# A change to a kernel

A Trainium2 kernel in raw Bass. Each change is traced through the code before it is run; then its result is given, and at the end why.

## The inputs

The reference program's inputs, by name, type and shape:

~~~text
L0_attn_x: float32 [4, 512, 128]
L0_attn_w_qkv: float32 [128, 384]
L0_attn_w_proj: float32 [128, 128]
L0_ffn_Wg: float32 [8, 128, 128]
L0_ffn_Wu: float32 [8, 128, 128]
L0_ffn_Wd: float32 [8, 128, 128]
L0_ffn_Wr: float32 [128, 8]
L0_ffn_temperature: float32 [1]
L1_attn_Wq: float32 [128, 128]
L1_attn_bq: float32 [128]
L1_attn_Wk: float32 [128, 128]
L1_attn_bk: float32 [128]
L1_attn_Wv: float32 [128, 128]
L1_attn_bv: float32 [128]
L1_attn_Wo: float32 [128, 128]
L1_attn_bo: float32 [128]
L1_ffn_router_w: float32 [32, 128]
L1_ffn_router_bias: float32 [32]
L1_ffn_gate_w: float32 [32, 128, 128]
L1_ffn_up_w: float32 [32, 128, 128]
L1_ffn_down_w: float32 [32, 128, 128]
L1_ffn_sgate_w: float32 [512, 128]
L1_ffn_sup_w: float32 [512, 128]
L1_ffn_sdown_w: float32 [128, 512]
~~~

## The kernel

This version passes the check below. Parts that the changes do not touch are left out, as marked.

~~~python
import math
from contextlib import ExitStack
import numpy as np
import concourse.bass as bass
from concourse import mybir
F32 = mybir.dt.float32
F32R = mybir.dt.float32r
U32 = mybir.dt.uint32
I32 = mybir.dt.int32
ALU = mybir.AluOpType
ACT = mybir.ActivationFunctionType
AX = mybir.AxisListType.X
P = 128
class Signal:
    def __init__(self, sem, step=1):
        self.sem, self.step, self.base = sem, step, 0
        self.inc = sem, step
    def __call__(self, n):
        return self.sem, self.base + n * self.step
    def ends(self, n):
        self.base += n * self.step
def build(nc, a, out):
    B, S, D = a["x"].shape
    T = B * S
    NT = T // P
    TB = S // P
    GW = 4 * P
    NG = T // GW
    PE, DVE, SCL, POOL, SP = nc.tensor, nc.vector, nc.scalar, nc.gpsimd, nc.sync
    with ExitStack() as ctx:
        def sb(name, shape, dt=F32, scope=ctx):
            return scope.enter_context(nc.sbuf_tensor(name, shape, dt))
        def signal(name, step=1):
            return Signal(ctx.enter_context(nc.semaphore(name)), step)
        banks = ctx.enter_context(nc.psum_tensor("banks", [P, 8, 512], F32))
        bank = [banks[:, n, :] for n in range(8)]
        x = sb("x", [P, NT, D])
        ROW = D + 12
        rows_x = sb("rows_x", [P, NT, ROW])
        xn = rows_x[:, :, 0:D]
        xnT = sb("xnT", [P, T])
        ident = sb("ident", [P, P])
        ident2 = sb("ident2", [P, 64])
        headmask = sb("headmask", [P, 16])
        blockones = sb("blockones", [P, P])
        iota_e = sb("iota_e", [P, 32])
        mhalf = sb("mhalf", [P, NT])
        ones, before = sb("ones", [P, P]), sb("before", [P, P])
        upto = sb("upto", [32, 64])
        steps64, full64 = sb("steps64", [32, 32]), sb("full64", [32, 32])
        own2, own64, row64, spare = sb("own2", [P, 2]), sb("own64", [P, 2]), sb("row64", [P, 1]), sb("spare", [P, P])
        zeros = sb("zeros", [P, ROW])
# ... lines 53 to 58 stand in the diff
        pool_const, dve_const = signal("pool_const"), signal("dve_const")
        n_small = [0]
        CENTER, LOWER, UPPER = 1.0 / math.e, 0.5 - math.log(4.0 / 3.0), 0.5
        xr = a["x"].rearrange("b (t p) d -> p (b t) d", p=P)
        def load_x(g):
            SP.dma_start(x[:, 4 * g:4 * g + 4, :], xr[:, 4 * g:4 * g + 4, :]).then_inc(*x_loaded[g].inc)
        load_x(0)
        load_x(1)
        def load_small(name, shape, src):
            t = sb(name, shape)
            SCL.dma_start(t[:], src).then_inc(*small_loaded.inc)
            n_small[0] += 1
            return t
        Wr0, temp = sb("Wr0", [D, 8]), sb("temp", [P, 1])
        SCL.dma_start(Wr0[:, :], a["Wr"]).then_inc(*route_loaded.inc)
        SCL.dma_start(temp[:, :], a["temp"].rearrange("(o a) -> o a", o=1).broadcast_to([P, 1])).then_inc(*route_loaded.inc)
        wqkv = load_small("wqkv", [D, 3 * D], a["wqkv"])
        wproj = load_small("wproj", [D, D], a["wproj"])
        Wr1 = load_small("Wr1", [D, 32], a["WrT"])
        rbias = load_small("rbias", [P, 32], a["rbias"].rearrange("(o a) -> o a", o=1).broadcast_to([P, 32]))
        wq1, wk1, wv1, wo1 = (load_small(n, [D, D], a[n]) for n in ("Wq", "Wk", "Wv", "Wo"))
        bq1, bk1, bv1 = (load_small(n, [D, 1], a[n].rearrange("(d o) -> d o", o=1)) for n in ("bq", "bk", "bv"))
        bo1 = load_small("bo", [P, D], a["bo"].rearrange("(o d) -> o d", o=1).broadcast_to([P, D]))
        smalls = small_loaded(n_small[0])
        def constants():
            POOL.memset(ident[:, :], 0.0).then_inc(*pool_const.inc)
            POOL.memset(ident2[:, :], 0.0).then_inc(*pool_const.inc)
            POOL.memset(headmask[:, :], 1.0).then_inc(*pool_const.inc)
            POOL.iota(iota_e[:, :], pattern=[[1, 32]], base=0, channel_multiplier=0,
                      allow_small_or_imprecise_dtypes=True).then_inc(*pool_const.inc)
            POOL.memset(ones[:, :], 1.0).then_inc(*pool_const.inc)
            POOL.memset(zeros[:, :], 0.0).then_inc(*pool_const.inc)
            POOL.iota(steps64[:, :], pattern=[[64, 32]], base=0, channel_multiplier=0,
                      allow_small_or_imprecise_dtypes=True).then_inc(*pool_const.inc)
            POOL.iota(full64[:, :], pattern=[[64, 32]], base=63, channel_multiplier=0,
                      allow_small_or_imprecise_dtypes=True).then_inc(*pool_const.inc)
            POOL.iota(own2[:, :], pattern=[[1, 2]], base=0, channel_multiplier=2,
                      allow_small_or_imprecise_dtypes=True).then_inc(*pool_const.inc)
            POOL.iota(spare[:, :], pattern=[[P, P]], base=4 * T, channel_multiplier=1,
                      allow_small_or_imprecise_dtypes=True).then_inc(*pool_const.inc)
            POOL.iota(rows_x[:, :, D + 4:D + 8], pattern=[[4 * P, NT], [1, 4]], base=0, channel_multiplier=4,
                      allow_small_or_imprecise_dtypes=True).then_inc(*pool_const.inc)
            POOL.wait_ge(*pool_const(11))
            POOL.affine_select(out=ident[:, :], in_=ident[:, :], compare_op=ALU.not_equal, fill=1.0,
                               base=0, pattern=[[-1, P]], channel_multiplier=1).then_inc(*pool_const.inc)
            for n, base in enumerate((0, -64)):
                POOL.affine_select(out=ident2[:, :], in_=ident2[:, :], compare_op=ALU.not_equal, fill=1.0,
                                   base=base, pattern=[[-1, 64]], channel_multiplier=1).then_inc(*pool_const.inc)
                POOL.wait_ge(*pool_const(13 + n))
            POOL.affine_select(out=headmask[:, :], in_=headmask[:, :], compare_op=ALU.is_ge, fill=0.0,
                               base=0, pattern=[[-8, 16]], channel_multiplier=1).then_inc(*pool_const.inc)
            POOL.wait_ge(*pool_const(15))
            POOL.affine_select(out=headmask[:, :], in_=headmask[:, :], compare_op=ALU.is_ge, fill=0.0,
                               base=7, pattern=[[8, 16]], channel_multiplier=-1).then_inc(*pool_const.inc)
            POOL.memset(mhalf[:, :], -0.5).then_inc(*pool_const.inc)
            POOL.affine_select(out=before[:, :], in_=ones[:, :], compare_op=ALU.is_ge, fill=0.0,
                               base=-1, pattern=[[1, P]], channel_multiplier=-1).then_inc(*pool_const.inc)
            POOL.wait_ge(*pool_const(18))
            for n in range(2):
                POOL.affine_select(out=upto[:, 32 * n:32 * n + 32], in_=ones[0:32, 0:32], compare_op=ALU.is_ge, fill=0.0,
                                   base=-n, pattern=[[1, 32]], channel_multiplier=-1).then_inc(*pool_const.inc)
                POOL.wait_ge(*pool_const(19 + n))
            DVE.memset(blockones[0:64, 0:64], 1.0).then_inc(*dve_const.inc)
            DVE.memset(blockones[0:64, 64:P], 0.0).then_inc(*dve_const.inc)
            DVE.memset(blockones[64:P, 0:64], 0.0).then_inc(*dve_const.inc)
            DVE.memset(blockones[64:P, 64:P], 1.0).then_inc(*dve_const.inc)
            DVE.memset(off_center[:, :], 0.5 - CENTER).then_inc(*dve_const.inc)
            DVE.wait_ge(*pool_const(9))
            DVE.tensor_scalar(row64[:, :], own2[:, 0:1], 0.5, None, ALU.mult).then_inc(*dve_const.inc)
            DVE.wait_ge(*dve_const(6))
            DVE.tensor_scalar(row64[64:P, :], row64[64:P, :], -64.0, None, ALU.add).then_inc(*dve_const.inc)
            DVE.tensor_scalar(own64[:, :], own2[:, :], 64.0, None, ALU.mult).then_inc(*dve_const.inc)
            for engine in (PE, SCL, DVE, POOL, SP):
                engine.wait_ge(*pool_const(20))
                engine.wait_ge(*dve_const(8))
        dve_chain, pool_chain = signal("dve_chain"), signal("pool_chain")
        links = {"dve": 0, "pool": 0}
        def DV(instruction):
            instruction.then_inc(*dve_chain.inc)
            links["dve"] += 1
            DVE.wait_ge(*dve_chain(links["dve"]))
        def PO(instruction):
            instruction.then_inc(*pool_chain.inc)
            links["pool"] += 1
            POOL.wait_ge(*pool_chain(links["pool"]))
        def keep_busy(n, b):
            for _ in range(n):
                PE.matmul(b[:, 0:3 * D], ident[:, :], wqkv[:, :], start=True, stop=True)
        def keep_warm(n, b):
            for _ in range(n):
                PE.matmul(b[:, 0:P], ident[:, :], ident[:, :], start=True, stop=True)
# ... lines 150 to 156 stand in the diff
                ts = range(4 * g, 4 * g + 4)
                DVE.wait_ge(*ready)
                for t in ts:
                    last = DVE.bn_stats(out=stats[:, t, :], in_=x[:, t, :])
                DV(last)
# ... lines 162 to 174 stand in the diff
                    last = DVE.tensor_scalar(xn[:, t, :], x[:, t, :], mv[:, t, 0:1], rstd[:, t:t + 1], ALU.subtract, ALU.mult)
                last.then_inc(*xn_ready.inc)
            def transposes(self, g, meanwhile=0, b=6):
                if self.turn[g]:
                    PE.wait_ge(*xT_ready(self.turn[g]))
                keep_busy(meanwhile, bank[6])
                PE.wait_ge(*xn_ready(self.turn[g] + 1))
                for t in range(4):
                    last = PE.transpose(bank[b][:, t * P:(t + 1) * P], xn[:, 4 * g + t, :], ident[:, :])
                last.then_inc(*xT_transposed.inc)
            def copy(self, g, b=6):
                SCL.wait_ge(*self.transposed(g))
                SCL.copy(xnT[:, g * GW:(g + 1) * GW], bank[b][:, :]).then_inc(*xT_ready.inc)
            def transposed(self, g):
# ... lines 189 to 195 stand in the diff
                self.w = sb(f"w{name}", [P, 3, P], F32, scope)
                self.high, self.low = (sb(f"w_{n}{name}", [P, 2, P], F32R, scope) for n in ("high", "low"))
        kept = [Expert(f"{n}") for n in range(4)]
        sg = [sb(f"sg{p}", [P, GW]) for p in range(2)]
        hT = [sb(f"hT{p}", [P, GW]) for p in range(2)]
        wtab = sb("wtab", [P, NT, 32])
        x_high_ready, x_low_ready = signal("x_high_ready"), signal("x_low_ready")
        expert_loaded = [signal(f"expert_loaded{n}", 16) for n in range(2)]
        w_high_ready, w_low_ready = signal("w_high_ready"), signal("w_low_ready")
        scaled_done, wtab_ready, sorted_low_ready = signal("scaled_done"), signal("wtab_ready"), signal("sorted_low_ready")
        gate_done, up_done, down_done = signal("gate_done"), signal("up_done"), signal("down_done")
        silu_done, hidden_done, added = signal("silu_done"), signal("hidden_done"), signal("added")
        logits_done = signal("logits_done")
        route_exp_in, route_exp_done = signal("route_exp_in"), signal("route_exp_done")
        r_home = sb("r_home", [P, 4, NT, 32])
        r = {n: r_home[:, i, :, :] for i, n in enumerate("abcd")}
        top = sb("top", [P, NT, 8])
        topi = sb("topi", [P, NT, 8], U32)
        topf = sb("topf", [P, NT, 8])
        red = {n: sb(f"red_{n}", [P, NT]) for n in ("a", "b", "c", "d")}
        class FFN0:
            E = 8
            PARTS = ((0, 1), (1, 2), (2, NG))
            @staticmethod
            def logits(g, norm):
                PE.wait_ge(*norm.ready(g))
                if g in (1, 2):
                    PE.wait_ge(*route_exp_in(g))
                for t in range(4 * g, 4 * g + 4):
                    last = PE.matmul(bank[7][:, 256 + t * 8:264 + t * 8], xnT[:, t * P:(t + 1) * P], Wr0[:, :], start=True, stop=True)
                last.then_inc(*logits_done.inc)
            @staticmethod
            def scalar_route(n):
                lo, hi = FFN0.PARTS[n]
                z, fb = (r[k][:, 4 * lo:4 * hi, 0:8] for k in "ad")
                SCL.wait_ge(*route_exp_in(n + 1))
                SCL.activation(z, z, ACT.Tanh, scale=0.5).then_inc(*route_exp_done.inc)
                SCL.wait_ge(*route_exp_done(3 * n + 1))
                SCL.activation(fb, z, ACT.Abs, scale=0.5, bias=off_center[:, 0:1]).then_inc(*route_exp_done.inc)
                SCL.wait_ge(*route_exp_done(3 * n + 2))
                SCL.activation(fb, fb, ACT.Tanh, scale=-1.0 / 0.6).then_inc(*route_exp_done.inc)
            @staticmethod
            def route(n):
                lo, hi = FFN0.PARTS[n]
                ids, N = slice(4 * lo, 4 * hi), 4 * (hi - lo)
                z, spot, w, fb = (r[k][:, ids, 0:8] for k in "abcd")
                total, none = (red[k][:, ids] for k in "ab")
                def all8(ap2):
                    return ap2.unsqueeze(2).broadcast_to([P, N, 8])
                DVE.wait_ge(*logits_done(hi))
                DVE.tensor_scalar(z, bank[7][:, 256 + 32 * lo:256 + 32 * hi].rearrange("p (t e) -> p t e", e=8), temp[:, 0:1], None,
                                  ALU.mult).then_inc(*route_exp_in.inc)
                yield "read"
                DVE.wait_ge(*route_exp_done(3 * n + 3))
                DV(DVE.tensor_scalar(w, fb, -1.0, 1.0, ALU.mult, ALU.add))
                DVE.reciprocal(w, w)
                DV(DVE.tensor_scalar(spot, z, 2.0 * LOWER - 1.0, None, ALU.is_ge))
                DV(DVE.scalar_tensor_tensor(out=fb, in0=fb, scalar=1.0, in1=w, op0=ALU.add, op1=ALU.mult))
                yield "powers"
                DVE.scalar_tensor_tensor(out=z, in0=z, scalar=2.0 * UPPER - 1.0, in1=spot, op0=ALU.is_le, op1=ALU.mult)
                DV(DVE.tensor_tensor(w, fb, fb, ALU.mult))
                DV(DVE.tensor_tensor(w, w, fb, ALU.mult))
                DV(DVE.tensor_tensor(w, w, z, ALU.mult))
                yield "cubes"
                DV(DVE.tensor_reduce(out=total, in_=w, axis=AX, op=ALU.add))
                DVE.tensor_scalar(none, total, 1e-8, None, ALU.is_lt)
                for t in range(4 * lo, 4 * hi):
                    last = DVE.max(out=top[:, t, :], in_=r["d"][:, t, 0:8])
                DV(last)
                yield "zone"
                for t in range(4 * lo, 4 * hi):
                    last = DVE.max_index(out=topi[:, t, :], in_max=top[:, t, :], in_values=r["d"][:, t, 0:8])
                DV(last)
                DV(DVE.tensor_copy(topf[:, ids, 0:2], topi[:, ids, 0:2]))
                yield "best"
                io = iota_e[:, 0:8].unsqueeze(1).broadcast_to([P, N, 8])
                DVE.tensor_tensor(z, io, all8(topf[:, ids, 0]), ALU.is_equal)
                DV(DVE.tensor_tensor(spot, io, all8(topf[:, ids, 1]), ALU.is_equal))
                DV(DVE.tensor_tensor(z, z, spot, ALU.add))
                DV(DVE.tensor_tensor(z, z, all8(none), ALU.mult))
# ... lines 276 to 301 left out
        class Routed:
            loaded = signal("routed_loaded", 16)
            w, scratch = sb("routed_w", [P, NE, 3 * P]), sb("routed_scratch", [P, 64 * P])
# ... lines 305 to 336 left out
        class Sorted:
            def __init__(self, name, scope, norm, splits, steps, ins, outs, following, output=None):
                def own_sb(n, shape, dt=F32):
                    return sb(f"{n}_{name}", shape, dt, scope)
                self.own_sb, self.scope, self.norm, self.following, self.output = own_sb, scope, norm, following, output
                self.splits, self.first, self.steps, self.ins, self.outs = splits, steps, steps + 4 * SHARED, ins, outs
                self.now = steps + 2 * SHARED
                self.so_far = own_sb("so_far", [P, NG + 1, NE])
                self.place, self.row_of = own_sb("place", [P, 4 * TOPK]), own_sb("row_of", [P, NG, 4 * TOPK], U32)
                self.taken, self.sums, self.start = own_sb("taken", [P, 2 * NE]), own_sb("sums", [P, 3, 2 * NE]), own_sb("start", [P, 3, NE])
                self.column, self.tiles_of, self.taken_row = own_sb("column", [32, 16]), own_sb("tiles_of", [32, 3, 32]), own_sb("taken_row", [P, NE])
                self.spread32 = product[0:32, :, :].rearrange("p t e -> p (t e)")[:, 0:4 * P].rearrange("p (c j) -> p c j", j=P)
                self.chosen, self.rows_of = own_sb("chosen", [P, NE]), own_sb("rows_of", [P, NE])
                self.within, self.opened = own_sb("within", [P, 2, 3, NE]), own_sb("opened", [P, 2, 3, NE])
                self.found, self.facts = own_sb("found", [P, 2, 3, 3, NE]), own_sb("facts", [P, 2, 4])
                self.power, self.whole = own_sb("power", [P, 4, TOPK]), own_sb("whole", [P, 4, TOPK])
                self.table = own_sb("table", [1, 2, 2, PAIRS_OF_TILES], I32)
                self.expert_at, self.spare_at, self.valid = (own_sb(n, [P, PAIRS_OF_TILES]) for n in ("expert_at", "spare_at", "valid"))
            VECTOR = ("variance", "normalised", "scores", "top", "hot", "counted", "weights", "rows")
            SOON = dict(variance=0, normalised=1, transposes=2, copy=3, logits=3, split=4, scores=4, top=4, hot=5, counted=5,
# ... lines 357 to 367 left out
            def pool_dispatch(self, g, power_ahead_of):
                POOL.wait_ge(*rows_ready(g + 1))
                for i in range(4 * TOPK):
                    if i in power_ahead_of:
                        self.norm.power(power_ahead_of[i])
                    POOL.indirect_dma_start(sorted_rows, bass.IndirectOffsetOnAxis(self.row_of[:, g, i:i + 1], 0),
                                            rows_x[:, 4 * g + i // TOPK, :], None).then_inc(*dispatched_of[g].inc)
            def vector_group(self, g, updated):
                ts, ids = range(4 * g, 4 * g + 4), slice(4 * g, 4 * g + 4)
                self.norm.statistics(g, updated[g])
                yield "variance"
# ... lines 379 to 422 left out
                DVE.scalar_tensor_tensor(out=self.row_of[:, g, :].rearrange("p (t n) -> p t n", n=TOPK), in0=experts, scalar=float(T),
# ... lines 424 to 456 left out
            def vector_first_table(self):
# ... lines 458 to 464 left out
                DVE.memset(self.facts[:, :, 2:3], float(ROWS))
# ... lines 466 to 477 left out
                DV(DVE.tensor_scalar(taken[:, :], sums[:, 1, :], float(FIRST_TILES), None, ALU.min))
# ... lines 479 to 511 left out
            def vector_facts(self, facts_of_tile, V):
# ... lines 513 to 532 left out
                DV(DVE.scalar_tensor_tensor(out=facts[:, :, 3], in0=facts[:, :, 1], scalar=-float(ROWS), in1=own64[:, :], op0=ALU.mult, op1=ALU.add))
                last = DVE.scalar_tensor_tensor(out=facts[:, :, 1], in0=facts[:, :, 0], scalar=float(T), in1=facts[:, :, 3], op0=ALU.mult, op1=ALU.add)
# ... lines 535 to 1011 left out
        def ffn0(updated, outer, norm, srt=None, following=None):
# ... lines 1013 to 1016 left out
            ys = [sb(f"ys{p}_{name}", [P, GW], F32, inner) for p in range(2)]
# ... lines 1018 to 1058 left out
            def pool_engine():
# ... lines 1060 to 1087 left out
                if srt:
                    POOL.wait_ge(*zeroed(NE))
                    for g, power_ahead_of in enumerate(({6: 1}, {4: 2}, {3: 3}, {})):
                        srt.pool_dispatch(g, power_ahead_of)
# ... lines 1092 to 1142 left out
            def vector_engine():
# ... lines 1144 to 1178 left out
                for s in range(now):
# ... lines 1180 to 1205 left out
                    for g in groups_at(s, "variance"):
                        assert next(pieces[g]) == "variance"
# ... lines 1208 to 1300 left out
        def attn0(updated, scope, norm):
            def own(name, shape):
                return sb(name, shape, F32, scope)
# ... lines 1304 to 1311 left out
            qS = sb("qS", [STACK + H, NG4, T], F32R, scope)
# ... lines 1313 to 1375 left out
            def turn(signal_of_turn, n, b):
# ... lines 1377 to 1402 left out
            def pool_engine():
# ... lines 1404 to 1425 left out
                for n in range(5):
                    for b in range(B):
                        POOL.wait_ge(*turn(scaled_ready, n + 1, b))
# ... lines 1429 to 1445 left out
            def scalar_engine():
# ... lines 1447 to 1492 left out
                for n in range(5):
                    for b in range(B):
                        if n:
                            SCL.wait_ge(*turn(next_ready, n, b))
                        SCL.mul(scaled[b][:, :, 0:M], A[b][:, :, 0:M], 0.84375)
                    for b in range(B):
                        SCL.wait_ge(*turn(Q_ready, n + 1, b))
# ... lines 1500 to 1529 left out
            def vector_engine():
# ... lines 1531 to 1637 left out
                for n in range(6):
                    for b in range(B):
                        DVE.wait_ge(*turn(AA_mm, n + 1, b))
# ... lines 1641 to 1644 left out
                    for b in range(B):
                        DVE.wait_ge(*turn(QQ_mm, n + 1, b))
                        if n < 5:
                            DVE.wait_ge(*turn(part_ready, n + 1, b))
                            combine(A[b][:, :, 0:M], product(b)[:, :, 0:M], -0.25, A_part[b][:, :, :], ALU.add)
                        DVE.wait_ge(*turn(Q_ready, n + 1, b))
                        combine(y[b], y_part[b][:, :, :], 2.75, product(b)[:, :, M:TC],
                                ALU.add).then_inc(*next_ready.inc)
                        DVE.wait_ge(*turn(next_ready, n + 1, b))
# ... lines 1654 to 1692 left out
            def tensor_engine():
# ... lines 1694 to 1793 left out
                def scores1(i):
                    b, t, h = i // 8, i // 2 % 4, i % 2
                    if i < 2:
                        PE.wait_ge(*turn(next_ready, 6, 0))
# ... lines 1798 to 1808 left out
                for n in range(6):
                    for b in range(B):
                        if n == 0:
                            PE.wait_ge(*y_ready(b + 1 if b < 2 else B))
                        else:
                            PE.wait_ge(*turn(next_ready, n, b))
                        times(b, A[b], slice(0, TC), AA_mm)
                    for b in range(B):
                        if n == 5 and b > 1:
                            scores1(b - 2)
                        PE.wait_ge(*turn(Q_ready, n + 1, b))
                        times(b, Q[b], slice(0, TC), QQ_mm)
                def landmark_values(b):
                    PE.wait_ge(*turn(next_ready, 6, max(b, 2)))
# ... lines 1823 to 1828 left out
                def turn_maxima(b, half):
# ... lines 1830 to 1832 left out
                    else:
                        PE.wait_ge(*turn(next_ready, 6, 3))
# ... lines 1835 to 1882 left out
                        for i in AHEAD[b][piece]:
                            scores1(i)
                    def turned(n):
                        if TURNED[b][n]:
                            turn_maxima(*TURNED[b][n])
                    if b < B:
                        scores_turned(b, 0)
                        scores_turned(b, 1)
                    ahead(0)
                    if b:
                        values1(b - 1, 1)
                    if b < B:
                        scores_turned(b, 2)
                        scores_turned(b, 3)
                    ahead(1)
                    if b == B:
                        keep_busy(1, bank[0])
                    if b:
                        spread1(b - 1)
                    if b < B:
                        scores_turned(b, 4)
                    ahead(2)
                    turned(0)
                    if b < B:
                        scores_turned(b, 5)
                    ahead(3)
                    if b == B:
                        keep_busy(1, bank[0])
                    if b:
                        output(b - 1)
                    if b < B:
                        scores_turned(b, 6)
                    ahead(4)
                    turned(1)
                    if b < B:
                        scores_turned(b, 7)
                    ahead(5)
                    if b < B:
                        values1(b, 0)
                    turned(2)
            sync_engine()
            pool_engine()
            scalar_engine()
            vector_engine()
            tensor_engine()
            done = [res_done(b + 1) for b in range(B)]
            for signal_of_b in (q_mm, k_mm, v_mm, q_ready, k_ready, v_ready):
                signal_of_b.ends(B)
            res_done.ends(B)
            return done
        def attn1(earlier, outer, norm, srt):
            inner = outer.enter_context(ExitStack())
            def own(name, shape):
                return sb(name, shape, F32, inner)
            NW = 2 * S // P - 1
            HALVES = [range(0, NW, 2), range(1, NW, 2)]
            WA = len(HALVES[0])
            SC = 1.0 / math.sqrt(8.0)
            Ew, EwT = ([own(f"{n}{h}", [P, len(HALVES[h]), P]) for h in range(2)] for n in ("Ew", "EwT"))
            mw, sw = own("mw", [P, B, NW]), own("sw", [P, B, NW])
            oT, qT, kT = zip(*([own(f"{n}{p}", [P, S]) for n in ("oT", "qT1", "kT1")] for p in range(2)))
            vw1 = own("vw1", [P, (NW + 1) * D])
            own("returns", [P, 8 * P])
            vw = [own("vw0", [P, (NW + 1) * D]), vw1]
            sc_mm, mw_ready, ew_ready, ew_scaled = (signal(n) for n in ("sc_mm", "mw_ready", "ew_ready", "ew_scaled"))
            sums_ready, ew_divided = signal("sums_ready"), signal("ew_divided")
            ewT_mm, ewT_ready, ov_mm, oT_ready, po_mm = (signal(n) for n in ("ewT_mm", "ewT_ready", "ov_mm", "oT_ready", "po_mm"))
            done = [res_done(b + 1) for b in range(B)]
            steps = 4 * SHARED
            LATE = dict(normalised=2, transposes=3, copy=3, logits=4, split=4, scores=4, top=5, hot=5, counted=5, exp=5, rank=6,
                        weights=6, rows=6, low=7)
            FIRST_TABLE = (0, 1, 2)
            now = srt.now
            LAST = B - 1
            def pool_engine():
                norm.power(1)
                earlier.pool_pair(2)
                earlier.pool_pair(3)
                srt.norm.power(0)
                POOL.wait_ge(*xn_ready(srt.norm.turn[0] + 1))
# ... lines 1963 to 1969 stand in the diff
                def evict_q(b):
                    SCL.wait_ge(*q_mm(b + 1))
                    SCL.activation(qT[b % 2][:, :], bank[0][:, :], ACT.Identity, bias=bq1[:, 0:1], scale=SC).then_inc(*q_ready.inc)
                def evict_k(b):
                    SCL.wait_ge(*k_mm(b + 1))
                    SCL.activation(kT[b % 2][:, :], bank[1][:, :], ACT.Identity, bias=bk1[:, 0:1]).then_inc(*k_ready.inc)
                def evict_v(b, parts=(0, 1)):
                    for h, n in ((0, 4), (1, NW - 4)):
                        if h not in parts:
                            continue
                        SCL.wait_ge(*v_mm(2 * b + h + 1))
                        SCL.copy(vw[b % 2][:, 4 * h * D:(4 * h + n) * D], bank[2 + h][:, 0:n * P]).then_inc(*v_ready.inc)
                def exp(b, h):
                    SCL.wait_ge(*mw_ready(2 * b + h + 1))
                    if b > 0:
                        SCL.wait_ge(*ewT_mm(2 * b + h - 1))
                    for k in range(len(HALVES[h])):
                        w = WA * h + k
                        last = SCL.activation(Ew[h][:, k, :], bank[h][:, k * P:(k + 1) * P], ACT.Exp, bias=mw[:, b, w:w + 1],
                                              accum_out=sw[:, b, w:w + 1])
                    last.then_inc(*ew_ready.inc)
                def evict(b, h):
                    SCL.wait_ge(*ewT_mm(2 * b + h + 1))
                    if b > 0:
                        SCL.wait_ge(*ov_mm(2 * b + h - 1))
                    SCL.copy(EwT[h][:, :, :].rearrange("p w q -> p (w q)"), bank[2 + h][:, 0:len(HALVES[h]) * P]).then_inc(*ewT_ready.inc)
                def averages(b):
                    bo, o = bank[4 + b % 2], oT[b % 2]
                    SCL.wait_ge(*ov_mm(2 * b + 2))
                    if b > 1:
                        SCL.wait_ge(*res_done(b - 1))
                    SCL.activation(o[:, 0:64], bo[:, 0:64], ACT.Identity, bias=bv1[:, 0:1])
                    SCL.activation(o[:, 64:S - 64], bo[:, 64:S - 64], ACT.Identity, bias=bv1[:, 0:1], scale=0.5)
                    SCL.activation(o[:, S - 64:S], bo[:, S - 64:S], ACT.Identity, bias=bv1[:, 0:1]).then_inc(*oT_ready.inc)
                SCL.wait_ge(*bias_ready(1))
                SCL.activation(primed[:, :], off_center[:, :], ACT.Exp)
                evict_q(0)
                evict_k(0)
                evict_v(0, (0,))
                def divide(b, h):
                    SCL.wait_ge(*sums_ready(2 * b + h - 1))
                    for k in range(len(HALVES[h])):
                        w = WA * h + k
                        last = SCL.mul(Ew[h][:, k, :], Ew[h][:, k, :], sw[:, b, w:w + 1])
                    last.then_inc(*ew_divided.inc)
                exp(0, 0)
                exp(0, 1)
                evict_v(0, (1,))
                evict(0, 0)
                evict(0, 1)
                norm.copy(1)
                averages(0)
                SCL.wait_ge(*earlier.back_here[2])
                evict_q(1)
                evict_k(1)
                evict_v(1)
                srt.norm.copy(0)
                exp(1, 0)
                exp(1, 1)
                srt.scalar_exp(0)
                divide(1, 0)
                divide(1, 1)
                evict(1, 0)
                evict(1, 1)
                srt.scalar_split(0)
                averages(1)
                norm.copy(2, 7)
                evict_q(2)
                evict_k(2)
                evict_v(2)
                for b in (2, 3):
                    exp(b, 0)
                    exp(b, 1)
                    srt.norm.copy(b - 1)
                    divide(b, 0)
                    divide(b, 1)
                    srt.scalar_exp(b - 1)
                    if b == 2:
                        norm.copy(3)
                    evict(b, 0)
                    if b == 2:
# ... lines 2051 to 2066 left out
            def vector_engine():
# ... lines 2068 to 2104 left out
                routed_piece(0, "variance")
# ... lines 2106 to 2118 left out
                routed_piece(1, "variance")
                for b in (2, 3):
# ... lines 2121 to 2134 left out
                    routed_piece(b, "variance")
# ... lines 2136 to 2295 left out
        with ExitStack() as scope:
            updated = ffn0([s(1) for s in x_loaded], scope, norms[0], following=norms[1])
        clear_sorted_rows(range(EARLY))
        with ExitStack() as scope:
            updated = attn0(updated, scope, norms[1])
        with ExitStack() as scope:
            one = Sorted("0", scope, norms[3], NG, 32, 3, 9, norms[4])
            ffn0(updated, scope, norms[2], srt=one)
        with ExitStack() as scope:
            two = Sorted("1", scope, norms[5], 0, 0, 0, 0, None, out.rearrange("b (t p) d -> p (b t) d", p=P))
            attn1(one, scope, norms[4], two)
# ... lines 2307 to 2338 left out
~~~

## The check

Each version is built for the chip and then run in the instruction-level simulator with its race detector on. The run must end, and the outputs must be finite and agree with the reference within bounds. A version can fail by a data race, a semaphore race, a deadlock, NaN or inf, wrong values, a read of memory that it has not written, or a refusal by the build. The simulator fills memory that was never written with NaN and refuses most reads of bytes that still belong to an earlier tile. The race detector takes semaphore waits and drains, with what follows from them, as order. Queue order serves between TensorE's matmuls and transposes, except in the row-tile case below; on another engine it does not order a compute instruction's write after an earlier compute instruction's read, whatever the distance. It also counts as data races, when nothing orders them, two engines on one PSUM bank and 32-partition quadrant, reads included; two matmuls from different row tiles of one tiling mode into one bank and quadrant; and two Pool instructions in which different Q7 cores both read or both write the same 16 partitions, the cores being counted from each operand's start partition. A wait on an engine's compute instruction covers its earlier compute instructions. Most reads of SBUF or PSUM bytes last written under another tensor's name are refused, padding included.

## Change 1, to the kernel above

~~~diff
--- before.py
+++ after.py
@@ -53,6 +53,7 @@
         off_center, primed = sb("off_center", [P, 1]), sb("primed", [P, 1])
         stats = sb("stats", [P, NT, 6])
         mv = sb("mv", [P, NT, 2])
+        half_var, guess, square = sb("half_var", [P, 4]), sb("guess", [P, 4]), sb("square", [P, 4])
         rstd = sb("rstd", [P, NT])
         x_loaded = [signal(f"x_loaded{g}", 16) for g in range(NG)]
         small_loaded, route_loaded = signal("small_loaded", 16), signal("route_loaded", 16)
@@ -150,7 +151,8 @@
         var_ready, rstd_ready, xn_ready = signal("var_ready"), signal("rstd_ready"), signal("xn_ready")
         xT_transposed, xT_ready = signal("xT_transposed"), signal("xT_ready")
         class Norm:
-            def __init__(self, first, order=None, turn=None):
+            def __init__(self, first, order=None, turn=None, rooted=()):
+                self.rooted = rooted
                 self.first, self.order = first, order or range(first, first + NG)
                 self.turn = turn or self.order
             def statistics(self, g, ready):
@@ -162,13 +164,28 @@
                 for t in ts:
                     last = DVE.bn_aggr(out=mv[:, t, :], in_=stats[:, t, :])
                 DV(last)
-                DVE.tensor_scalar(rstd[:, 4 * g:4 * g + 4], mv[:, 4 * g:4 * g + 4, 1], 1e-5, None, ALU.add).then_inc(*var_ready.inc)
+                variance = DVE.tensor_scalar(rstd[:, 4 * g:4 * g + 4], mv[:, 4 * g:4 * g + 4, 1], 1e-5, None, ALU.add)
+                if g in self.rooted:
+                    DV(variance)
+                    self.root(g)
+                else:
+                    variance.then_inc(*var_ready.inc)
+            def root(self, g):
+                v, y = rstd[:, 4 * g:4 * g + 4], guess[:, :]
+                DVE.tensor_scalar(half_var[:, :], v, -0.5, None, ALU.mult)
+                DV(DVE.tensor_scalar(y.bitcast(I32), v.bitcast(I32), 1, None, ALU.arith_shift_right))
+                DV(DVE.tensor_scalar(y.bitcast(I32), y.bitcast(I32), -1.0, float(0x5f3759df), ALU.mult, ALU.add))
+                for n in range(3):
+                    DV(DVE.tensor_tensor(square[:, :], y, y, ALU.mult))
+                    DV(DVE.tensor_tensor(square[:, :], square[:, :], half_var[:, :], ALU.mult))
+                    DV(DVE.scalar_tensor_tensor(out=y if n < 2 else v, in0=square[:, :], scalar=1.5, in1=y, op0=ALU.add, op1=ALU.mult))
             def power(self, g):
                 r = rstd[:, 4 * g:4 * g + 4]
                 POOL.wait_ge(*var_ready(self.order[g] + 1))
                 POOL.tensor_tensor(r, r, mhalf[:, 4 * g:4 * g + 4], ALU.pow).then_inc(*rstd_ready.inc)
             def normalise(self, g):
-                DVE.wait_ge(*rstd_ready(self.order[g] + 1))
+                if g not in self.rooted:
+                    DVE.wait_ge(*rstd_ready(self.order[g] + 1))
                 if self.first:
                     DVE.wait_ge(*norms[self.first // NG - 1].transposed(g))
                 for t in range(4 * g, 4 * g + 4):
@@ -189,7 +206,7 @@
                 return xT_transposed(self.turn[g] + 1)
             def ready(self, g):
                 return xT_ready(self.turn[g] + 1)
-        norms = [Norm(NG * n) for n in range(4)] + [Norm(16, (16, 17, 19, 20), (16, 17, 19, 21)), Norm(20, (18, 21, 22, 23), (18, 20, 22, 23))]
+        norms = [Norm(NG * n) for n in range(4)] + [Norm(16, (16, 17, 19, 20), (16, 17, 19, 21)), Norm(20, (18, 21, 22, 23), (18, 20, 22, 23), (2, 3))]
         x_high, x_low = sb("x_high", [P, T], F32R), sb("x_low", [P, T], F32R)
         class Expert:
             def __init__(self, name, scope=ctx):
@@ -1963,7 +1980,7 @@
                 norm.power(2)
                 norm.power(3)
                 srt.pool_dispatch(0, {4: 1})
-                srt.pool_dispatch(1, {3: 2})
+                srt.pool_dispatch(1, {})
                 srt.pool_dispatch(2, {1: 3})
                 srt.pool_dispatch(3, {})
             def scalar_engine():
~~~

### Trace

Step 1. Hunks in order.
- Line 53: three new SBUF tensors `half_var`, `guess`, `square`, each `[P, 4]` fp32, 16 bytes of data per partition.
- `Norm.__init__`: new argument `rooted=()`, stored on the object.
- `statistics`: the `rstd` write increments `var_ready` only for groups not in `rooted`; a rooted group chains it through `DV` and calls `root(g)`.
- `root`: new DVE inverse square root on `rstd`, `guess`, `half_var`, `square`.
- `normalise`: the `rstd_ready` wait is skipped for rooted groups.
- `norms[5]` receives `(2, 3)` as `rooted`.
- `attn1`'s Pool program: `srt.pool_dispatch(1, {3: 2})` becomes `srt.pool_dispatch(1, {})`. The line `srt.pool_dispatch(2, {1: 3})` stays as context.

Step 2. Allocation. Growth is 48 bytes of data per partition plus any padding, and the total cannot be formed from the printed lines. Each new name must be written before it is read. `half_var` is written whole by the `-0.5` multiply, `guess` by the shift, `square` by the first `tensor_tensor`. All three first reads follow those writes under the same names, so NaN fill is not met here.

Step 3. Are the DVE dependencies inside `root` ordered? `DV(variance)` increments `dve_chain` and makes DVE wait, so `v` has landed. The `half_var` multiply has no wait of its own, but the next instruction, the shift, goes through `DV`, and a wait on an engine's compute instruction covers its earlier compute instructions. The shift reads `v` and writes `y`, the affine step rewrites `y` after a wait, and each loop trip waits three times. At n=0 and n=1 the result goes to `y`; at n=2 it goes to `v`, after every earlier read of `v` has been waited for. Group 3's `root` reuses the buffers after group 2's last `DV`. No unordered pair appears on DVE.

Step 4. Is the arithmetic right? `square` = y² · (−var/2); then (square + 1.5) · y is the Newton step for 1/√var. The seed is 0x5f3759df minus the shifted bits. The affine step runs in fp32, since the Trainium skill's VectorE page says integer operands are converted and are exact only below 2^24. Values near 1.6e9 are rounded by some tens of units in the bit pattern, a relative error far below the seed's own few percent. Three Newton steps remove it. The shift amount of 1 is an integer on an int32 view of 4-byte data. Nothing printed shows an operand rule broken; all operands are SBUF tensors of equal width starting at partition 0.

Step 5. `normalise` without the wait: for groups 2 and 3 of `norms[5]`, `rstd` now comes from DVE itself, and `root` ends in `DV`, so `xn` reads a finished value. The remaining wait on `norms[4].transposed(g)` stays, because `self.first` is 20.

Step 6. Count `var_ready`. Its one printed increment is in `statistics`, one per unrooted group. `norms[0]` to `norms[3]` give 4 each, 16 in all. `norms[4]` has `rooted=()` and gives 4, at positions 16, 17, 19, 20 of its order. `norms[5]` has order `(18, 21, 22, 23)`; groups 0 and 1 give 2, at positions 18 and 21. Groups 2 and 3, positions 22 and 23, now give none. The total is 16 + 4 + 2 = 22; it was 24.

Step 7. Which waits ask for how much? `power(g)` waits `var_ready(self.order[g] + 1)`. For `norms[5]`: `power(0)` asks 19, `power(1)` asks 22, `power(2)` would ask 23, `power(3)` would ask 24. For `norms[4]` the asks are 17, 18, 20, 21. All through 22 can be met, since the dropped positions are the last two. `var_ready` has step 1 and no `ends` on it is printed, so its base stays 0.

Step 8. Are `power(2)` and `power(3)` both gone from the Pool program? In `attn1`, `srt` is `two = Sorted("1", scope, norms[5], ...)`, so `self.norm` inside `pool_dispatch` is `norms[5]`. Trips by hand:
- `srt.norm.power(0)` near the top: asks 19, reached.
- `srt.pool_dispatch(0, {4: 1})`: at i=4, `if i in power_ahead_of: self.norm.power(power_ahead_of[i])` calls `power(1)`, asking 22, reached once group 1's statistics finish.
- `srt.pool_dispatch(1, {})`: no power call. The removed `{3: 2}` was `power(2)`.
- `srt.pool_dispatch(2, {1: 3})`: after `POOL.wait_ge(*rows_ready(g + 1))`, at i=0 one indirect DMA is issued; at i=1 the dictionary has key 1, so `power(3)` runs.
- `srt.pool_dispatch(3, {})`: none.

So the edit of the call site took out group 2's power but left group 3's, although `rooted` names both. The loop reaches i=1 provided 4 * TOPK exceeds 1, which holds for any TOPK of at least 1.

Step 9. What does that leftover call do? `POOL.wait_ge(*var_ready(24))` blocks the Pool queue. `statistics(3)` of `norms[5]` takes the `if g in self.rooted` branch: `DV(variance)` raises `dve_chain`, not `var_ready`. The semaphore therefore stops at 22. `power` has no guard on `rooted`, so nothing skips the wait.

Step 10. Could the leftover `POOL.tensor_tensor(r, r, ..., ALU.pow)` race with the DVE writes of `rstd` instead? It sits behind the wait at 24 and is never issued, so neither a race on `rstd` nor a doubly rooted value is reached.

Step 11. What hangs with it? The Pool queue never issues the remaining dispatches of group 2 (i from 1 up) nor any of group 3, so `dispatched_of[2]` and `dispatched_of[3]` stay short of their counts. The readers of those signals stand in left-out lines. The stall of Pool itself is already enough: that engine does not finish.

Step 12. Remaining place: `rstd_ready`. It is raised by `power` alone. `norms[5]` groups 0 and 1 wait for 19 and 22, and the powers before the stall number 16 + 4 + 2 = 22, so these waits are met and the earlier part of the run proceeds.

Step 13. Weighing. The new DVE arithmetic appears ordered and numerically sound, and the removed `rstd_ready` wait has a replacement in the `DV` chain. The certain fault is the unmatched wait: Pool asks `var_ready` for 24, and only 22 increments exist on any schedule. No earlier fault was found that would be met before it. The forecast is a run that never ends, Pool stuck at the `power(3)` inside `pool_dispatch(2, {1: 3})`.

Verdict before the run: it deadlocks (chance of passing: 3 in 100).

### Result

The version deadlocked.

~~~text
DeadlockException: Deadlock detected!
simulate(): machine quiescent with 14 timeline(s) still parked — deadlock:
  Core 0: PL is stuck at I-11802 (TensorTensor, kernel.py:185): var_ready (Sem110) is 22 and must be >= 24. Everything found on this core that adds to it has run; DVE I-12245 (TensorScalarPtr, kernel.py:167) is the last in program order.
  Core 0: PE is stuck at I-16243 (Matmult, kernel.py:887): tile_loaded1 (Sem147) is 1024 and must be >= 1152. ACT I-14491 (DMACopy, kernel.py:783) would add 16, but comes 6 instructions after I-14475, where ACT is stuck; 47 more instructions would add to it.
  Core 0: DVE is stuck at I-15559 (EventSemaphore, just before kernel.py:823): silu_ready (Sem160) is 23 and must be >= 24. ACT I-14548 (Activation, kernel.py:759) would add 1, but comes 22 instructions after I-14475, where ACT is stuck; 16 more instructions would add to it.
  Core 0: ACT is stuck at I-14475 (TensorLoad, kernel.py:777): third_dispatched (Sem170) is 272 and must be >= 512. PL I-11805 (DM
~~~

## Trying a fix

Steps 8 and 9 found it: Pool is stuck at `power(3)`, with `var_ready` at 22 against 24, called from `srt.pool_dispatch(2, {1: 3})`. ACT's `third_dispatched`, 272 of 512, waits behind Pool. The repair drops that call, since `root(3)` already writes this `rstd`.

~~~diff
--- before.py
+++ after.py
@@ -1982,5 +1982,5 @@
                 srt.pool_dispatch(0, {4: 1})
                 srt.pool_dispatch(1, {})
-                srt.pool_dispatch(2, {1: 3})
+                srt.pool_dispatch(2, {})
                 srt.pool_dispatch(3, {})
             def scalar_engine():
~~~

With the key gone, no Pool wait asks `var_ready` for more than 22, and group 2's dispatches run on. `normalise(3)` of `norms[5]` needs no `rstd_ready`, so no count falls short. What remains open is the numerical path of `root`, which the hang may have kept from the outputs, and any wait in left-out lines on `rstd_ready` or on Pool's progress. Both look unlikely to fail; a pass is expected. Chance of passing: 88 in 100.

The patched version passed the check.

The patched version passed, which confirms that the leftover `power(3)` was the fault and that the rooted groups need no other call from Pool; it was not run on a chip. The patch cures the fault and gives up nothing of the change: `root` still serves groups 2 and 3. A guard on `rooted` inside `power` would be another place to mend, but no run tested it.

## Why change 1 failed

A wait for at least a count can end only if that many increments exist, and here the code alone settles both numbers. Before the change every `statistics` call incremented `var_ready`, 24 in all, so the wait in `power(3)` was met. The repair is a cure, since `root` already leaves the finished value in `rstd`. A chip would hang too (not run): the Trainium skill's page "Debugging Trainium Hangs" gives an unsatisfiable semaphore wait as a usual cause.

The trace in hindsight. The forecast before the run was right. Step 8 decided it by finding `power(3)` still called at i = 1, and steps 6, 7 and 9 supplied the arithmetic; these steps hold.

Step 11 left the readers of `dispatched_of[2]` open, since their lines are left out; the message shows ACT waiting on `third_dispatched`, likely that signal. Step 4 closed the operand question because nothing printed shows a rule broken. The patched version passes, so in the simulator the new DVE chain, its shift and three Newton steps, and the dropped `rstd_ready` wait are accepted. For the chip that pass settles nothing.

To carry over. When some groups stop incrementing a shared counting semaphore, recount its total and list every remaining wait on it, including calls made through dictionary arguments such as `{1: 3}`. Each wait that asks for more than the new total must be dropped, skipped or given a lower count, or the missing increments must be supplied.
